# Dummy matmuls to keep TensorE warm across idle gaps, and an earlier start for the first shared-expert projection

A Trainium2 kernel in raw Bass, reviewed for correctness before it was run.

## The reference

~~~python
import numpy as np
import jax
import jax.numpy as jnp
def _softmax(x, axis=-1):
    return jax.nn.softmax(x, axis=axis)
def _gelu(x):
    return jax.nn.gelu(x, approximate=True)
def _silu(x):
    return jax.nn.silu(x)
def _sigmoid(x):
    return jax.nn.sigmoid(x)
def _layernorm(x, axis=-1, eps=1e-05):
    m = jnp.mean(x, axis=axis, keepdims=True)
    v = jnp.var(x, axis=axis, keepdims=True)
    return (x - m) / jnp.sqrt(v + eps)
def _scatter_add(tgt, idx, src, axis=0):
    return tgt.at[idx].add(src)
def _segment_sum(src, seg, n):
    return jax.ops.segment_sum(src, seg, n)
kernel_name = 'mk_adaln_d2_jaxref_r8_2d658a'
def setup_inputs(seed: int=0):
    np.random.seed(seed)
    _w = jnp.asarray
    def _L0_attn_setup():
        import jax, jax.numpy as jnp
        import numpy as np
        B, T, C = (8, 128, 256)
        def wkv(time_decay, time_first, k, v):
            w = -jnp.exp(time_decay)
            u = time_first
            b, t, c = k.shape
            k_t = jnp.transpose(k, (1, 0, 2))
            v_t = jnp.transpose(v, (1, 0, 2))
            def step(carry, kv):
                p, q, o = carry
                kt, vt = kv
                no = jnp.maximum(o, u + kt)
                A = jnp.exp(o - no)
                Bc = jnp.exp(u + kt - no)
                y = (A * p + Bc * vt) / (A * q + Bc)
                no2 = jnp.maximum(w + o, kt)
                A2 = jnp.exp(w + o - no2)
                B2 = jnp.exp(kt - no2)
                return ((A2 * p + B2 * vt, A2 * q + B2, no2), y)
            init = (jnp.zeros((b, c), k.dtype), jnp.zeros((b, c), k.dtype), jnp.full((b, c), -1e+38, k.dtype))
            _, y = jax.lax.scan(step, init, (k_t, v_t))
            return jnp.transpose(y, (1, 0, 2))
        key = jax.random.key(seed)
        k1, k2, k3, k4, k5 = jax.random.split(key, 5)
        x = jax.random.normal(k1, (B, T, C), dtype=jnp.float32)
        W_rvk = jax.random.normal(k2, (3 * C, C), dtype=jnp.float32) / np.sqrt(C).astype(np.float32)
        W_out = jax.random.normal(k3, (C, C), dtype=jnp.float32) / np.sqrt(C).astype(np.float32)
        time_decay = jax.random.normal(k4, (C,), dtype=jnp.float32) * 0.1
        time_first = jax.random.normal(k5, (C,), dtype=jnp.float32) * 0.1
        return {'x': x, 'W_rvk': W_rvk, 'W_out': W_out, 'time_decay': time_decay, 'time_first': time_first}
    _L0_attn_in = _L0_attn_setup()
    def _L0_ffn_setup():
        import jax, jax.numpy as jnp
        import numpy as np
        H = 256
        M = 176
        E = 32
        TOPK = 6
        G = 8
        TOPK_G = 4
        SH = 2
        B, S = (1, 128)
        key = jax.random.key(seed)
        ks = jax.random.split(key, 9)
        sc = 0.02
        return {'x': jax.random.normal(ks[0], (B, S, H), dtype=jnp.float32), 'w_router': jax.random.normal(ks[1], (H, E), dtype=jnp.float32) * sc, 'corr_bias': jax.random.normal(ks[2], (E,), dtype=jnp.float32) * 0.1, 'gate_w': jax.random.normal(ks[3], (E, H, M), dtype=jnp.float32) * sc, 'up_w': jax.random.normal(ks[4], (E, H, M), dtype=jnp.float32) * sc, 'down_w': jax.random.normal(ks[5], (E, M, H), dtype=jnp.float32) * sc, 'sh_gate_w': jax.random.normal(ks[6], (H, M * SH), dtype=jnp.float32) * sc, 'sh_up_w': jax.random.normal(ks[7], (H, M * SH), dtype=jnp.float32) * sc, 'sh_down_w': jax.random.normal(ks[8], (M * SH, H), dtype=jnp.float32) * sc}
    _L0_ffn_in = _L0_ffn_setup()
    _L0_c = _w((lambda *s: np.random.randn(*s).astype(np.float32) * 0.05)(2, 256))
    _L0_wmod = _w((lambda *s: np.random.randn(*s).astype(np.float32) * 0.05)(256, 6 * 256) * 256 ** (-0.5))
    def _L1_attn_setup():
        import jax, jax.numpy as jnp
        import numpy as np
        C_RGLRU = 8.0
        def _rg_lru(x, wa, ba, wx, bx, lam):
            r = jax.nn.sigmoid(jnp.einsum('bld,ed->ble', x, wa) + ba)
            i = jax.nn.sigmoid(jnp.einsum('bld,ed->ble', x, wx) + bx)
            log_a = -C_RGLRU * r * jax.nn.softplus(lam)
            a = jnp.exp(log_a)
            mult = jnp.sqrt(jnp.maximum(1.0 - jnp.exp(2.0 * log_a), 0.0))
            b = mult * (i * x)
            def combine(c1, c2):
                a1, b1 = c1
                a2, b2 = c2
                return (a1 * a2, a2 * b1 + b2)
            _, h = jax.lax.associative_scan(combine, (a, b), axis=1)
            return h
        key = jax.random.key(seed)
        ks = jax.random.split(key, 12)
        B, L, D, R = (4, 256, 256, 320)
        s_d = 1.0 / np.sqrt(D)
        s_r = 1.0 / np.sqrt(R)
        s_c = 1.0 / np.sqrt(R * 4)
        return {'x': jax.random.normal(ks[0], (B, L, D), jnp.float32), 'w1': jax.random.normal(ks[1], (R, D), jnp.float32) * s_d, 'b1': jnp.zeros((R,), jnp.float32), 'conv_w': jax.random.normal(ks[2], (R, R, 4), jnp.float32) * s_c, 'conv_b': jnp.zeros((R,), jnp.float32), 'wa': jax.random.normal(ks[3], (R, R), jnp.float32) * s_r, 'ba': jnp.zeros((R,), jnp.float32), 'wx': jax.random.normal(ks[4], (R, R), jnp.float32) * s_r, 'bx': jnp.zeros((R,), jnp.float32), 'lam': jax.random.uniform(ks[5], (R,), jnp.float32, 0.5, 2.0), 'w2': jax.random.normal(ks[6], (D, R), jnp.float32) * s_r, 'b2': jnp.zeros((D,), jnp.float32)}
    _L1_attn_in = _L1_attn_setup()
    def _L1_ffn_setup():
        import jax, jax.numpy as jnp
        import numpy as np
        B, S, D, H = (4, 256, 256, 1024)
        def fwht(x):
            orig_shape = x.shape
            n = orig_shape[-1]
            x = x.reshape(-1, n)
            h = 1
            while h < n:
                xb = x.reshape(-1, n // (2 * h), 2, h)
                a = xb[:, :, 0, :]
                b = xb[:, :, 1, :]
                x = jnp.stack([a + b, a - b], axis=2).reshape(-1, n)
                h *= 2
            scale = jnp.asarray(1.0 / np.sqrt(n), dtype=x.dtype)
            return (x * scale).reshape(orig_shape)
        key = jax.random.key(seed)
        kx, k1, k2, k3 = jax.random.split(key, 4)
        x = jax.random.normal(kx, (B, S, D), dtype=jnp.float32)
        W1 = jax.random.normal(k1, (H, D), dtype=jnp.float32) * (1.0 / np.sqrt(D))
        W2 = jax.random.normal(k2, (D, H), dtype=jnp.float32) * (1.0 / np.sqrt(H))
        W3 = jax.random.normal(k3, (H, D), dtype=jnp.float32) * (1.0 / np.sqrt(D))
        return {'x': x, 'W1': W1, 'W2': W2, 'W3': W3}
    _L1_ffn_in = _L1_ffn_setup()
    _L1_c = _w((lambda *s: np.random.randn(*s).astype(np.float32) * 0.05)(2, 256))
    _L1_wmod = _w((lambda *s: np.random.randn(*s).astype(np.float32) * 0.05)(256, 6 * 256) * 256 ** (-0.5))
    _d = {'L0_attn_x': _L0_attn_in['x'], 'L0_attn_W_rvk': _L0_attn_in['W_rvk'], 'L0_attn_W_out': _L0_attn_in['W_out'], 'L0_attn_time_decay': _L0_attn_in['time_decay'], 'L0_attn_time_first': _L0_attn_in['time_first'], 'L0_ffn_w_router': _L0_ffn_in['w_router'], 'L0_ffn_corr_bias': _L0_ffn_in['corr_bias'], 'L0_ffn_gate_w': _L0_ffn_in['gate_w'], 'L0_ffn_up_w': _L0_ffn_in['up_w'], 'L0_ffn_down_w': _L0_ffn_in['down_w'], 'L0_ffn_sh_gate_w': _L0_ffn_in['sh_gate_w'], 'L0_ffn_sh_up_w': _L0_ffn_in['sh_up_w'], 'L0_ffn_sh_down_w': _L0_ffn_in['sh_down_w'], 'L0_c': _L0_c, 'L0_wmod': _L0_wmod, 'L1_attn_w1': _L1_attn_in['w1'], 'L1_attn_b1': _L1_attn_in['b1'], 'L1_attn_conv_w': _L1_attn_in['conv_w'], 'L1_attn_conv_b': _L1_attn_in['conv_b'], 'L1_attn_wa': _L1_attn_in['wa'], 'L1_attn_ba': _L1_attn_in['ba'], 'L1_attn_wx': _L1_attn_in['wx'], 'L1_attn_bx': _L1_attn_in['bx'], 'L1_attn_lam': _L1_attn_in['lam'], 'L1_attn_w2': _L1_attn_in['w2'], 'L1_attn_b2': _L1_attn_in['b2'], 'L1_ffn_W1': _L1_ffn_in['W1'], 'L1_ffn_W2': _L1_ffn_in['W2'], 'L1_ffn_W3': _L1_ffn_in['W3'], 'L1_c': _L1_c, 'L1_wmod': _L1_wmod}
    _x0 = _d['L0_attn_x']
    _d['L0_attn_x'] = jax.random.normal(jax.random.fold_in(jax.random.key(seed), 1), (2, 512, 256), dtype=_x0.dtype)
    del _x0
    return _d
def reference(L0_attn_x, L0_attn_W_rvk, L0_attn_W_out, L0_attn_time_decay, L0_attn_time_first, L0_ffn_w_router, L0_ffn_corr_bias, L0_ffn_gate_w, L0_ffn_up_w, L0_ffn_down_w, L0_ffn_sh_gate_w, L0_ffn_sh_up_w, L0_ffn_sh_down_w, L0_c, L0_wmod, L1_attn_w1, L1_attn_b1, L1_attn_conv_w, L1_attn_conv_b, L1_attn_wa, L1_attn_ba, L1_attn_wx, L1_attn_bx, L1_attn_lam, L1_attn_w2, L1_attn_b2, L1_ffn_W1, L1_ffn_W2, L1_ffn_W3, L1_c, L1_wmod):
    def _L0_attn_ref(x, W_rvk, W_out, time_decay, time_first):
        import jax, jax.numpy as jnp
        import numpy as np
        B, T, C = (8, 128, 256)
        def wkv(time_decay, time_first, k, v):
            w = -jnp.exp(time_decay)
            u = time_first
            b, t, c = k.shape
            k_t = jnp.transpose(k, (1, 0, 2))
            v_t = jnp.transpose(v, (1, 0, 2))
            def step(carry, kv):
                p, q, o = carry
                kt, vt = kv
                no = jnp.maximum(o, u + kt)
                A = jnp.exp(o - no)
                Bc = jnp.exp(u + kt - no)
                y = (A * p + Bc * vt) / (A * q + Bc)
                no2 = jnp.maximum(w + o, kt)
                A2 = jnp.exp(w + o - no2)
                B2 = jnp.exp(kt - no2)
                return ((A2 * p + B2 * vt, A2 * q + B2, no2), y)
            init = (jnp.zeros((b, c), k.dtype), jnp.zeros((b, c), k.dtype), jnp.full((b, c), -1e+38, k.dtype))
            _, y = jax.lax.scan(step, init, (k_t, v_t))
            return jnp.transpose(y, (1, 0, 2))
        rvk = jnp.einsum('btc,dc->btd', x, W_rvk)
        r, v, k = jnp.split(rvk, 3, axis=-1)
        y = jax.nn.sigmoid(r) * wkv(time_decay, time_first, k, v)
        return jnp.einsum('btc,dc->btd', y, W_out)
    def _L0_ffn_ref(x, w_router, corr_bias, gate_w, up_w, down_w, sh_gate_w, sh_up_w, sh_down_w):
        import jax, jax.numpy as jnp
        import numpy as np
        H = 256
        M = 176
        E = 32
        TOPK = 6
        G = 8
        TOPK_G = 4
        SH = 2
        B, S = (1, 128)
        b, s, h = x.shape
        xf = x.reshape(-1, h)
        T = xf.shape[0]
        logits = xf @ w_router
        scores = jax.nn.sigmoid(logits)
        sfc = scores + corr_bias
        grp = sfc.reshape(T, G, E // G)
        top2, _ = jax.lax.top_k(grp, 2)
        group_scores = top2.sum(-1)
        _, gidx = jax.lax.top_k(group_scores, TOPK_G)
        group_mask = jax.nn.one_hot(gidx, G, dtype=jnp.float32).sum(axis=1) > 0
        score_mask = jnp.repeat(group_mask, E // G, axis=1)
        masked = jnp.where(score_mask, sfc, -jnp.inf)
        _, topk_idx = jax.lax.top_k(masked, TOPK)
        topk_w = jnp.take_along_axis(scores, topk_idx, axis=1)
        combine = jnp.zeros((T, E), dtype=x.dtype).at[jnp.arange(T)[:, None], topk_idx].add(topk_w)
        g = jnp.einsum('th,ehm->etm', xf, gate_w)
        u = jnp.einsum('th,ehm->etm', xf, up_w)
        eo = jnp.einsum('etm,emh->eth', jax.nn.silu(g) * u, down_w)
        routed = jnp.einsum('te,eth->th', combine, eo)
        shared = jax.nn.silu(xf @ sh_gate_w) * (xf @ sh_up_w) @ sh_down_w
        return (routed + shared).reshape(b, s, h)
    def _L1_attn_ref(x, w1, b1, conv_w, conv_b, wa, ba, wx, bx, lam, w2, b2):
        import jax, jax.numpy as jnp
        import numpy as np
        C_RGLRU = 8.0
        def _rg_lru(x, wa, ba, wx, bx, lam):
            r = jax.nn.sigmoid(jnp.einsum('bld,ed->ble', x, wa) + ba)
            i = jax.nn.sigmoid(jnp.einsum('bld,ed->ble', x, wx) + bx)
            log_a = -C_RGLRU * r * jax.nn.softplus(lam)
            a = jnp.exp(log_a)
            mult = jnp.sqrt(jnp.maximum(1.0 - jnp.exp(2.0 * log_a), 0.0))
            b = mult * (i * x)
            def combine(c1, c2):
                a1, b1 = c1
                a2, b2 = c2
                return (a1 * a2, a2 * b1 + b2)
            _, h = jax.lax.associative_scan(combine, (a, b), axis=1)
            return h
        h = jax.nn.silu(jnp.einsum('bld,rd->blr', x, w1) + b1)
        hc = h.transpose(0, 2, 1)
        hc = jax.lax.conv_general_dilated(hc, conv_w, window_strides=(1,), padding=[(3, 3)], rhs_dilation=(2,), dimension_numbers=('NCH', 'OIH', 'NCH'))
        hc = hc + conv_b[None, :, None]
        h = hc.transpose(0, 2, 1)
        h = _rg_lru(h, wa, ba, wx, bx, lam)
        return jnp.einsum('blr,dr->bld', h, w2) + b2
    def _L1_ffn_ref(x, W1, W2, W3):
        import jax, jax.numpy as jnp
        import numpy as np
        B, S, D, H = (4, 256, 256, 1024)
        def fwht(x):
            orig_shape = x.shape
            n = orig_shape[-1]
            x = x.reshape(-1, n)
            h = 1
            while h < n:
                xb = x.reshape(-1, n // (2 * h), 2, h)
                a = xb[:, :, 0, :]
                b = xb[:, :, 1, :]
                x = jnp.stack([a + b, a - b], axis=2).reshape(-1, n)
                h *= 2
            scale = jnp.asarray(1.0 / np.sqrt(n), dtype=x.dtype)
            return (x * scale).reshape(orig_shape)
        up_gate = jnp.einsum('bsd,hd->bsh', x, W1)
        up_lin = jnp.einsum('bsd,hd->bsh', x, W3)
        hidden = jax.nn.silu(up_gate) * up_lin
        hidden = fwht(hidden)
        out = jnp.einsum('bsh,dh->bsd', hidden, W2)
        return out
    x = L0_attn_x
    mod = (_silu(L0_c) @ L0_wmod).reshape(L0_c.shape[0], 6, 1, -1)
    sa, ca, ga, sb, cb, gb = (mod[:, 0], mod[:, 1], mod[:, 2], mod[:, 3], mod[:, 4], mod[:, 5])
    ga = (2 * (ga >= 0) - 1) * jnp.maximum(jnp.abs(ga), 0.25)
    gb = (2 * (gb >= 0) - 1) * jnp.maximum(jnp.abs(gb), 0.25)
    h = _layernorm(x, axis=-1) * (1 + ca) + sa
    x = x + ga * _L0_attn_ref(h, L0_attn_W_rvk, L0_attn_W_out, L0_attn_time_decay, L0_attn_time_first)
    h = _layernorm(x, axis=-1) * (1 + cb) + sb
    x = x + gb * _L0_ffn_ref(h, L0_ffn_w_router, L0_ffn_corr_bias, L0_ffn_gate_w, L0_ffn_up_w, L0_ffn_down_w, L0_ffn_sh_gate_w, L0_ffn_sh_up_w, L0_ffn_sh_down_w)
    mod = (_silu(L1_c) @ L1_wmod).reshape(L1_c.shape[0], 6, 1, -1)
    sa, ca, ga, sb, cb, gb = (mod[:, 0], mod[:, 1], mod[:, 2], mod[:, 3], mod[:, 4], mod[:, 5])
    ga = (2 * (ga >= 0) - 1) * jnp.maximum(jnp.abs(ga), 0.25)
    gb = (2 * (gb >= 0) - 1) * jnp.maximum(jnp.abs(gb), 0.25)
    h = _layernorm(x, axis=-1) * (1 + ca) + sa
    x = x + ga * _L1_attn_ref(h, L1_attn_w1, L1_attn_b1, L1_attn_conv_w, L1_attn_conv_b, L1_attn_wa, L1_attn_ba, L1_attn_wx, L1_attn_bx, L1_attn_lam, L1_attn_w2, L1_attn_b2)
    h = _layernorm(x, axis=-1) * (1 + cb) + sb
    x = x + gb * _L1_ffn_ref(h, L1_ffn_W1, L1_ffn_W2, L1_ffn_W3)
    return x
_drawn_inputs = setup_inputs
def setup_inputs(seed=0):
    import zlib
    import numpy as np
    out = dict(_drawn_inputs(seed))
    spreads = {'L1_attn_b1': (0.0, 2.0),
     'L1_attn_conv_b': (0.0, 2.0),
     'L1_attn_ba': (0.0, 2.0),
     'L1_attn_bx': (0.0, 2.0),
     'L1_attn_b2': (0.0, 1.755)}
    factors = {'L0_attn_time_decay': 8.0,
     'L0_attn_time_first': 8.0,
     'L0_ffn_w_router': 8.0,
     'L0_ffn_corr_bias': 8.0,
     'L0_ffn_gate_w': 8.0,
     'L0_ffn_up_w': 8.0,
     'L0_ffn_down_w': 8.0,
     'L0_ffn_sh_gate_w': 8.0,
     'L0_ffn_sh_up_w': 8.0,
     'L0_ffn_sh_down_w': 8.0,
     'L1_attn_wa': 37.569,
     'L1_attn_lam': 64.0,
     'L1_attn_w1': 3.303,
     'L1_attn_wx': 5.756}
    for name, (base, spread) in spreads.items():
        noise = np.random.default_rng([zlib.crc32(name.encode()), seed]).standard_normal(out[name].shape)
        drawn = base * np.exp(spread * noise) if base else spread * noise
        out[name] = jnp.asarray(drawn.astype(out[name].dtype))
    for name, factor in factors.items():
        out[name] = (out[name] * factor).astype(out[name].dtype)
    return out
~~~

## The kernel before

This version passed the check below.

Parts that the change does not touch are left out, as marked.

~~~python
from contextlib import ExitStack
import numpy as np
import concourse.bass as bass
from concourse import mybir
F32 = mybir.dt.float32
F32R = mybir.dt.float32r
F16 = mybir.dt.float16
BF16 = mybir.dt.bfloat16
I32 = mybir.dt.int32
U32 = mybir.dt.uint32
ALU = mybir.AluOpType
ACT = mybir.ActivationFunctionType
AX = mybir.AxisListType
P = 128
B = 2
S = 512
C = 256
CT = C // P
NT = B * S // P
TB = S // P
E = 32
G = 8
EG = E // G
TOPG = 4
TOPK = 6
M = 176
MH = M // 2
SHM = 2 * M
SHT = 3
SH_ROWS = [P, P, SHM - 2 * P]
SLOT_TILES = 80
QUADS = SLOT_TILES // 4
TAIL = 3
SURE_QUADS = B * S * TOPK // (4 * P)
R = 320
RT = 3
R_ROWS = [P, P, R - 2 * P]
TAPS = 4
PAD = 3
SW = S + 2 * PAD
CONV_K = [(i, 2 * k) for i in range(2) for k in range(TAPS)] + [(2, 0), (2, 4)]
H = 1024
HT = H // P
GATE_ORDER = ((3, 4), (0, 1, 2)), ((0, 1, 2), (3, 4))
GATE_PASSES = (0, 0, (0, 1)), (1, 0, (0, 1)), (0, 1, (0, 1)), (0, 0, (2,)), (1, 0, (2,))
EPS = 1e-5
BIG = 3.0e38
NONE = -1.0e30
START = -1.0e38
(P_TD, P_TF, P_B1, P_CB, P_BA, P_BX, P_LAM, P_C0, P_C1, P_TOK, P_J, P_ZERO) = (
    0, 2, 4, 7, 10, 13, 17, 20, 24, 28, 36, 37)
P_COLS = 40
K_ID, K_TRI, K_HAD, K_IOTA, K_THR = 0, P, 2 * P, 3 * P, 4 * P
K_COLS = 4 * P + G
SA, CA, GA, SB, CB, GB = range(6)
RVK_ORDER = ([(c, i) for c in range(CT) for i in range(3)], [(c, i) for i in (0, 2, 1) for c in range(CT)])
RVK_COUNT = [{i: 3 * CT * b + RVK_ORDER[b].index((c, i)) + 1 for i in range(3)} for b in range(B) for c in range(CT)]
def two_layers(nc, x_in, small, consts, wmod0, wmod1, w_rvk, w_out, w_router, corr_bias,
               w_gu, w_dn, w_shgu, w_shdn, w_1, w_conv, w_gates, w_2, w_f13, w_f2, out):
    mod_dram = [nc.dram_tensor(f"mod_dram{i}", (B, 6 * C), F32, kind="Internal").ap() for i in range(2)]
    modg_dram = nc.dram_tensor("modg_dram", (B, 3 * C), F32, kind="Internal").ap()
    h2_dram = nc.dram_tensor("h2_dram", (B * S, C), F32, kind="Internal").ap()
    x1_dram = nc.dram_tensor("x1_dram", (P, NT * C), F32, kind="Internal").ap()
    y_dram = nc.dram_tensor("y_dram", (SLOT_TILES * P, C), F32, kind="Internal").ap()
    with ExitStack() as ctx:
        def sb(name, shape, dt=F32):
            return ctx.enter_context(nc.sbuf_tensor(name, shape, dt))
# ... lines 68 to 72 left out
        def sem(name):
            return ctx.enter_context(nc.semaphore(name))
        bank = [ctx.enter_context(nc.psum_tensor(f"bank{i}", [P, 512], F32)) for i in range(8)]
        GUW, DNW = 4 * M, 2 * C
# ... lines 77 to 90 left out
        con = sb("con", [P, K_COLS])
        ident = con[:, K_ID:K_ID + P]
        norm, norm_at = sb_at("norm", [P, NT, C])
        shared_y = norm
        hT, hT_at = sb_at("hT", [P, CT, B * S])
        stats = sb("stats", [P, NT, 6])
        mv = sb("mv", [P, NT, 2])
# ... lines 98 to 103 left out
        gb0 = sb("gb0", [P, B, C])
        sh_mem, sh_mem_at = sb_at("sh_mem", [P, CT * 2 * SHM + SHT * C])
        shgu = sh_mem[:, 0:CT * 2 * SHM].rearrange("p (k n) -> p k n", k=CT)
        shdn = sh_mem[:, CT * 2 * SHM:].rearrange("p (k n) -> p k n", k=SHT)
        router = sb("router", [P, CT, E])
        cbias = sb("cbias", [P, E])
        TW = 4 * C + 2 * C + 2 * 2 * M + 2 * C + 2 * C
# ... lines 111 to 156 left out
        OS = 8
        onehot_s = sb("onehot_s", [P, OS, P], F16)
        OJ = TB * TOPK
# ... lines 160 to 167 left out
        EARLY = 14
        take = carve(DN0, EARLY * GUW)
        X = take(NT * C).rearrange("p (t c) -> p t c", t=NT)
# ... lines 171 to 173 left out
        O = take(S + 1)
        Q = take(S + 1)
        PP = take(S + 1)
# ... lines 177 to 182 left out
        YG = 4
        tiles = lambda v, n: v.rearrange("p (i n) -> p i n", i=n)
        def parts(name, n, k):
            w, l = take1(n, name + "l")
            return [tiles(v, k) for v in (w, l, take1(n, name + "h")[1])]
# ... lines 188 to 198 left out
        X2 = take1(NT * C).rearrange("p (t c) -> p t c", t=NT)
        w2w, w2l, w2h = parts("w2", RT * C, RT)
        gatew, gatel, gateh = parts("gate", RT * 2 * R, RT)
        f2w, f2l = [tiles(v, HT) for v in take1(HT * C, "f2l")]
        f2t, f2h = [tiles(v, HT) for v in take1(HT * C, "f2h")]
# ... lines 204 to 214 left out
        x_r = rounded("x_r", hT_at, CT, 2 * S)
        xh, xl, xw = x_r[:, :, 0:S], x_r[:, :, S:2 * S], hT[:, :, S:2 * S]
        hc = tiles(sh_mem[:, 0:RT * S], RT)
        h1w.append(sh_mem[:, RT * S:RT * S + SW])
# ... lines 219 to 224 left out
        sp = sb("sp", [P, 6, RT])
        par_in, rvk_in, wout_in, route_in, sh_in = [sem(n) for n in (
            "par_in", "rvk_in", "wout_in", "route_in", "sh_in")]
        wm0_in = [sem(f"wm0_in{n}") for n in range(3)]
        x_in_s = [sem(f"x_in{b}") for b in range(B)]
# ... lines 230 to 252 left out
        exparg_ready, exp_ready = sem("exparg_ready"), sem("exp_ready")
        sig_ready, den_ready, inverse_ready, v_used = [sem(n) for n in (
            "sig_ready", "den_ready", "inverse_ready", "v_used")]
        modg_ready = sem("modg_ready")
        yT_ready = sem("yT_ready")
        proj_done = sem("proj_done")
        x_done = sem("x_done")
        logit_done, score_ready = sem("logit_done"), sem("score_ready")
        mask_ready, rank_done = sem("mask_ready"), sem("rank_done")
# ... lines 262 to 265 left out
        gidx_ready = sem("gidx_ready")
        shps_done, shsil_ready, shhid_ready = sem("shps_done"), sem("shsil_ready"), sem("shhid_ready")
        shy_done, shy_ready = sem("shy_done"), sem("shy_ready")
        tx_done, xgT_ready, gu_done, sil_ready, hid_ready, th_done, hidT_ready, dn_done, y_ready = [
            sem(n) for n in ("tx_done", "xgT_ready", "gu_done", "sil_ready", "hid_ready", "th_done",
                             "hidT_ready", "dn_done", "y_ready")]
        tile_idx_ready, gathers_begun = sem("tile_idx_ready"), sem("gathers_begun")
        comb_done = sem("comb_done")
        w1_done, h1_ready, conv_done = sem("w1_done"), sem("h1_ready"), sem("conv_done")
        gates_done, gates_ready, a_ready, a2_ready, mult_ready, hs_ready = [sem(n) for n in (
# ... lines 276 to 301 left out
        def _(sp_):
# ... lines 303 to 313 left out
            sp_.dma_start(cbias[:, :], corr_bias).then_inc(route_in, 16)
            sp_.dma_start(shgu[:, :, :], w_shgu).then_inc(sh_in, 16)
            sp_.dma_start(shdn[:, :, :], w_shdn).then_inc(sh_in, 16)
            sp_.wait_ge(modrow_ready, 3)
            sp_.dma_start(mod_dram[0][:, SB * C:(SB + 1) * C], modrow0[:, SB * C:(SB + 1) * C]).then_inc(mod_out[0], 16)
# ... lines 319 to 333 left out
            for b in range(B):
                sp_.wait_ge(x_done, b + 1)
                sp_.dma_start(x1_dram[:, b * TB * C:(b + 1) * TB * C],
                              X[:, b * TB:(b + 1) * TB, :].rearrange("p t c -> p (t c)")).then_inc(x1_out, 16)
# ... lines 338 to 372 left out
            for k in range(0, HT, 4):
                sp_.dma_start(f2w[:, k:k + 4, :], w_f2[:, k:k + 4, :]).then_inc(f2_in, 16)
            sp_.dma_start(w2w, w_2).then_inc(w2_in, 16)
            sp_.wait_ge(modrow_ready, 6)
            sp_.dma_start(mod_dram[1], modrow1).then_inc(mod_out[1], 16)
            sp_.wait_ge(mod_out[1], 16)
            for i in range(2):
                sp_.wait_ge(y_out[i], 32 * last_q + 32)
            for b in range(B):
                src = mod_dram[1][b:b + 1, GA * C:(GA + 1) * C].to_broadcast([P, C])
                sp_.dma_start(ga1[:, b, :], src).then_inc(modB_in[1], 16)
            for i in range(RT):
                sp_.dma_start(gatew[:, i, :], w_gates[:, i, :]).then_inc(gate_in, 16)
            sp_.wait_ge(comb_done, NT)
            for b in range(B):
                src = mod_dram[1][b:b + 1, GB * C:(GB + 1) * C].to_broadcast([P, C])
                sp_.dma_start(gb1[:, b, :], src).then_inc(modB_in[1], 16)
            for k in range(CT):
                for h in range(2):
                    sp_.dma_start(f13w[:, k, h * H:(h + 1) * H], w_f13[:, k, h * H:(h + 1) * H]).then_inc(f13_in, 16)
            ov = out.rearrange("(t p) c -> p t c", p=P)
            for b in range(B):
                sp_.wait_ge(x_done, 2 * B + b + 1)
                sp_.dma_start(ov[:, b * TB:(b + 1) * TB, :], X2[:, b * TB:(b + 1) * TB, :]).then_inc(out_out, 16)
            sp_.wait_ge(out_out, 16 * B)
        @block.tensor
        def _(pe):
            def mod_rows(layer, ns):
                wm = (wm0, wm1)[layer]
                for n in ns:
                    if layer == 0:
                        pe.wait_ge(wm0_in[n], 16)
                    elif n == 0:
                        pe.wait_ge(wm1_in, 16 * CT)
                    for k in range(CT):
                        mm = pe.matmul(bank[2 + n][0:B, :], silc[:, 4 * layer + B * k:4 * layer + B * (k + 1)],
                                       wm[:, k, n * 512:(n + 1) * 512], start=(k == 0), stop=(k == CT - 1))
                    mm.then_inc(modps_done, 1)
            def mod_cols(chunks, row, rows):
                pe.wait_ge(modrow_ready, rows)
                for n in chunks:
                    for h in range(CT):
                        j = CT * n + h
                        mm = pe.transpose(bank[5][:, B * j:B * (j + 1)], row[:, j * P:(j + 1) * P], ident[0:B, 0:B])
                mm.then_inc(modT_done, 1)
            def transposes(n, b, wait_free, banks=(0, 1)):
                pe.wait_ge(norm_ready, n + 1)
                if wait_free is not None:
                    pe.wait_ge(*wait_free)
                for c in range(CT):
                    for t in range(TB):
                        mm = pe.transpose(bank[banks[c]][:, t * P:(t + 1) * P], norm[:, b * TB + t, c * P:(c + 1) * P], ident)
                    mm.then_inc(normT_done, 1)
            def project(src, w, ks, b, rows, banks=(0, 1)):
                for t in range(TB):
                    for k in range(ks):
                        mm = pe.matmul(bank[banks[t // 2]][:, (t % 2) * C:(t % 2 + 1) * C], src(k, t), w[0:rows[k], k, :],
                                       start=(k == 0), stop=(k == ks - 1))
                mm.then_inc(proj_done, 1)
            pe.wait_ge(par_in, 32)
            pe.wait_ge(silc_ready, 1)
            mod_rows(0, range(1))
            mod_cols((SA, CA), modrow0, 1)
            for b in range(B):
                transposes(b, b, (hT_ready, CT * b) if b else None)
                if b == 0:
                    mod_rows(0, range(1, 3))
                pe.wait_ge(hT_ready, CT * (b + 1))
                if b == 0:
                    pe.wait_ge(rvk_in, 16)
                    pe.wait_ge(modrow_ready, 3)
                for c, i in RVK_ORDER[b]:
                    if (b, c, i) == (0, 1, 0):
                        mod_cols((SB, CB), modrow0, 3)
                        pe.wait_ge(modcol_ready, 2)
                    m0 = (2 - i) * C + c * P
                    if b:
                        pe.wait_ge(*((exparg_ready, 3 * c + 3), (v_used, c + 1), (sig_ready, c + 1))[i])
                    for k in range(CT):
                        mm = pe.matmul(bank[2 + 3 * c + i][:, :], rvk[:, k, m0:m0 + P],
                                       hT[:, k, b * S:(b + 1) * S], start=(k == 0), stop=(k == CT - 1))
                    mm.then_inc(rvk_done, 1)
            pe.wait_ge(wout_in, 16)
            pe.wait_ge(hT_ready, CT * B)
            for b in range(B):
                pe.wait_ge(yT_ready, CT * (b + 1))
                project(lambda k, t: hT[:, k, b * S + t * P:b * S + (t + 1) * P], wout, CT, b, [P] * CT, ((0, 1), (2, 3))[b])
            pe.wait_ge(route_in, 32)
            for b in range(B):
                transposes(B + b, b, (x_done, b + 1))
                pe.wait_ge(hT_ready, CT * (B + b + 1))
                for t in range(b * TB, (b + 1) * TB):
                    for k in range(CT):
                        mm = pe.matmul(bank[6][:, t * E:(t + 1) * E], hT[:, k, t * P:(t + 1) * P], router[:, k, :],
                                       start=(k == 0), stop=(k == CT - 1))
            mm.then_inc(logit_done, 1)
            def shared_in(b, parts):
                for m, h in (divmod(i, 2) for i in parts):
                    c0 = h * SHM + m * P
                    for k in range(CT):
                        mm = pe.matmul(bank[2 + 2 * m + h][0:SH_ROWS[m], :], shgu[:, k, c0:c0 + SH_ROWS[m]],
                                       hT[:, k, b * S:(b + 1) * S], start=(k == 0), stop=(k == CT - 1))
                    mm.then_inc(shps_done, 1)
            def shared_out(b, banks, ts):
                for t in ts:
                    for k in range(SHT):
                        mm = pe.matmul(bank[banks[t // 2]][:, (t % 2) * C:(t % 2 + 1) * C],
                                       sh_hid[0:SH_ROWS[k], k, t * P:(t + 1) * P], shdn[0:SH_ROWS[k], k, :],
                                       start=(k == 0), stop=(k == SHT - 1))
                if ts[-1] == TB - 1:
                    mm.then_inc(shy_done, 1)
            pe.wait_ge(sh_in, 32)
            pe.wait_ge(yT_ready, CT * B)
            shared_in(0, range(3))
            pe.wait_ge(mask_ready, 1)
            m16 = mask16[:, :, :].rearrange("p t e -> p (t e)")
            pe.matmul(bank[0][:, 0:NT * E], tri16[:, :], m16, start=True, stop=False, skip_group_check=True)
            for d in range(1, NT):
                pe.matmul(bank[0][:, d * E:NT * E], ones16[:, :], m16[:, 0:(NT - d) * E], start=False,
                          stop=(d == NT - 1), skip_group_check=True)
            for t in range(NT):
                mm = pe.matmul(bank[1][:, 0:E], ones16[:, :], m16[:, t * E:(t + 1) * E], start=(t == 0), stop=(t == NT - 1))
            mm.then_inc(rank_done, 1)
            pe.wait_ge(score_ready, 1)
            shared_in(0, range(3, 2 * SHT))
            pe.wait_ge(ej_ready, 1)
            pe.transpose(bank[1][0:1, 256:256 + SLOT_TILES], ej[:, :], ident[0:SLOT_TILES, 0:SLOT_TILES]).then_inc(ejT_done, 1)
            pe.wait_ge(shhid_ready, SHT)
            shared_out(0, (2, 3), range(1))
            for n in range(NT * TOPK):
                if n % TOPK == 0:
                    pe.wait_ge(tile_token_ready, n // TOPK + 1)
                pe.wait_ge(onehot_ready, n + 1)
                pe.matmul(bank[1][:, 128:128 + SLOT_TILES + 1], onehot_s[:, n % OS, :], onehot_j[:, n % OJ, :],
                          start=(n == 0), stop=(n == NT * TOPK - 1)).then_inc(onehot_used, 1)
                t, k = divmod(n, TOPK)
                if k == TOPK - 1 and 1 <= t < TB:
                    shared_out(0, (2, 3), range(t, t + 1))
            def tx(q, r):
                pe.wait_ge(xg_in[r], 16 * (q + 1))
                for c in range(CT):
                    mm = pe.transpose(bank[r % 2][:, c * P:(c + 1) * P], xg[r][:, c * P:(c + 1) * P], ident)
                mm.then_inc(tx_done, 1)
            def gate_up(q, r, e):
                pe.wait_ge(xgT_ready, 4 * q + (r + 1))
                for k in range(CT):
                    mm = pe.matmul(bank[2 + r % 2][:, 0:2 * M], xgT[r % 2][:, k * P:(k + 1) * P],
                                   gu[:, bass.ds(e[k], 2 * M)], start=(k == 0), stop=(k == CT - 1))
                mm.then_inc(gu_done, 1)
            def th(q, r):
                pe.wait_ge(hid_ready, 4 * q + (r + 1))
                for k in range(2):
                    mm = pe.transpose(bank[4 + r % 2][0:MH, k * P:(k + 1) * P], hid[r % 2][:, k * MH:(k + 1) * MH], ident)
                mm.then_inc(th_done, 1)
            def down(q, r, e):
                pe.wait_ge(hidT_ready, 4 * q + (r + 1))
                if not early(q, r, 2):
                    pe.wait_ge(y_ready, 4 * q + (r - 1))
                for k in range(2):
                    mm = pe.matmul(bank[6 + r % 2][:, 0:C], hidT[r % 2][:, k * P:(k + 1) * P],
                                   dn[:, bass.ds(e[2 + k], C)], start=(k == 0), stop=(k == 1))
                mm.then_inc(dn_done, 1)
            regs = [pe.alloc_register(f"expert{i}") for i in range(5)]
            def blocks(i):
                e = pe.snap(regs[i], min_val=0, max_val=E - 1)
                return [pe.snap(e * GUW + k * 2 * M) for k in range(CT)] + [pe.snap(e * DNW + k * C) for k in range(2)]
            def quad(q, first=False):
                pe.load(regs[0:4], eoff[0:1, bass.ds(4 * q, 4)])
                e_prev, e_next = blocks(0), blocks(1)
                for r in range(4):
                    e_now = e_next
                    if r == 1:
                        pe.load(regs[4], eoff[0:1, bass.ds(4 * q + 4, 1)])
                    tx(*near(q, r, 1))
                    if not (first and r == 0):
                        th(*near(q, r, -1))
                    gate_up(q, r, e_now)
                    if r < 3:
                        e_next = blocks(r + 2)
                    if not (first and r == 0):
                        down(*near(q, r, -1), e_prev)
                    e_prev = e_now
            pe.wait_ge(eoff_ready, 1)
            pe.wait_ge(gidx_ready, 1)
            pe.wait_ge(shy_ready, 1)
            pe.wait_ge(gu_early, 16 * 2)
            pe.wait_ge(gu_late, 16 * 3)
            pe.wait_ge(dn_in, 16 * 4)
            last_q = load_last(pe)
            tx(0, 0)
            quad(0, first=True)
            with pe.Fori(1, SURE_QUADS) as q:
                quad(q)
            with pe.Fori(0, (QUADS + 1 - SURE_QUADS) // TAIL) as g:
                with pe.If(TAIL * g + SURE_QUADS <= last_q + 1):
                    with pe.Fori(0, TAIL) as i:
                        q = TAIL * g + i + SURE_QUADS
                        with pe.If(q <= last_q):
                            quad(q)
                        with pe.If(q == last_q + 1):
                            pe.load(regs[4], eoff[0:1, bass.ds(4 * q, 1)])
                            e = blocks(4)
                            th(*near(q, 0, -1))
                            down(*near(q, 0, -1), e)
                    pe.nop()
            pe.wait_ge(y_ready, 4 * last_q + 4)
            pe.wait_ge(xgT_ready, 4 * last_q + 5)
            shared_in(1, range(2 * SHT))
            pe.wait_ge(shhid_ready, 2 * SHT)
            mod_rows(1, range(3))
            shared_out(1, (0, 1), range(TB))
            mod_cols((SA, CA, SB, CB), modrow1, 6)
            pe.wait_ge(f2_in, 32)
            pe.wait_ge(modrow_ready, 6)
            for h in range(HT):
                mm = pe.matmul(bank[(6, 7, 2, 3)[h // 2]][:, (h % 2) * C:(h % 2 + 1) * C],
                               con[:, K_HAD:K_HAD + P], f2w[:, h, :], start=True, stop=True)
                if h % 2:
                    mm.then_inc(had_done, 1)
            def products(*groups):
                for i, (wi, xi) in enumerate(((0, 0), (1, 0), (0, 1))):
                    for dst, w, x, w_first, waits, done in groups:
                        for k, pair in enumerate(zip(w[wi], x[xi])):
                            for at, signal, count in waits.get(i, ()):
                                if at == k:
                                    pe.wait_ge(signal, count)
                            lhs, rhs = pair if w_first else pair[::-1]
                            mm = pe.matmul(dst, lhs, rhs, start=(i == 0 and k == 0), stop=(i == 2 and k == len(w[0]) - 1),
                                           skip_group_check=len(groups) > 1)
                        if i == 2 and done is not None:
                            mm.then_inc(done, 1)
            def both(h, l, get):
                return get(h), get(l)
            def hidden1(b):
                pe.wait_ge(had_ready, 4)
                pe.wait_ge(w1_high, 1)
# ... lines 609 to 612 left out
                products(*[(bank[2 + m][0:R_ROWS[m], :],
                            both(w1h, w1l, lambda v: [v[:, k, m * P:m * P + R_ROWS[m]] for k in range(CT)]),
                            both(xh, xl, lambda v: [v[:, k, :] for k in range(CT)]),
                            True, waits if m == 0 else {}, w1_done) for m in range(RT)])
            def conv(b, ms):
                pe.wait_ge(conv_high, 1)
                for m in ms:
# ... lines 620 to 624 left out
                    products((bank[(7, 5, 6)[m]][0:R_ROWS[m], :],
                              both(convh, convl, lambda v: [v[:, k, m * P:m * P + R_ROWS[m]] for k in range(len(CONV_K))]),
                              both(h1h, h1l, lambda v: [v[i][:, o:o + S] for i, o in CONV_K]),
                              True, waits if m == ms[0] else {}, conv_done))
            def gates(b):
                pe.wait_ge(gate_high, 1)
                waits = {(0, 0): [(hc_high, RT * b + 1)], (0, 1): [(hc_high, RT * b + 2)],
                         (1, 0): [(gate_low, 1)], (1, 1): [],
                         (2, 0): [(hc_low, RT * b + 1)], (2, 1): [(hc_low, RT * b + 2)],
                         (3, 2): [(hc_high, RT * b + 3), (hc_low, RT * b + 3)], (4, 2): []}
                for i, ms in enumerate(GATE_ORDER[b]):
                    if b == 0 and i:
                        pe.wait_ge(h1_whole, 2 * RT)
                    if b and i:
                        pe.wait_ge(hc_whole, RT * 2)
                    for p, (w, x, ks) in enumerate(GATE_PASSES):
                        for m in ms:
                            for k in ks:
                                if i == 0 and m == ms[0]:
                                    for signal, count in waits[p, k]:
                                        pe.wait_ge(signal, count)
                                mm = pe.matmul(bank[2 + m][:, :], (gateh, gatel)[w][:, k, m * P:(m + 1) * P],
                                               (hch, hcl)[x][:, k, :], start=(p == 0 and k == 0), stop=(p == 4),
                                               skip_group_check=True)
                            if p == 4:
                                mm.then_inc(gates_done, 1)
            def project3(data, w, free, waits, ts=range(TB)):
                if free:
                    pe.wait_ge(*free)
                for t in ts:
                    products((bank[t // 2][:, (t % 2) * C:(t % 2 + 1) * C], w, data(t), False,
                              waits if t == ts[0] else {}, proj_done if t == TB - 1 else None))
            def recur_out(b, free):
                pe.wait_ge(ones_ready, 1)
                pe.wait_ge(w2_high, 1)
                rows = (P, P, R_ROWS[2] + 1)
                project3(lambda t: both(hsh, hsl, lambda v: [v[0:rows[k], k, t * P:(t + 1) * P] for k in range(RT)]),
                         both(w2h, w2l, lambda v: [v[0:rows[k], k, :] for k in range(RT)]), free,
                         {0: [(k, hs_high, RT * b + k + 1) for k in range(RT)], 1: [(0, w2_low, 1)],
                          2: [(k, hs_low, RT * b + k + 1) for k in range(RT)]})
            def ffn_in(b, hs_):
                x = both(xh, xl, lambda v: [v[:, k, :] for k in range(CT)])
                for pair in [(h,) for h in hs_] if hs_[0] else [(0, 1)] + [(h,) for h in hs_[2:]]:
                    n = HT * b + pair[-1]
                    if n >= 3:
                        pe.wait_ge(fhid_ready, n - 2)
                    waits = {0: [(0, f13_high, CT)] + [(k, hT_ready, CT * (6 + b) + k + 1) for k in range(CT)],
                             1: [(0, f13_low, CT)], 2: [(k, hT_low, CT * (2 + b) + k + 1) for k in range(CT)]}
                    products(*[(bank[2 + 2 * ((HT * b + h) % 3) + up][:, :],
                                both(f13h, f13l, lambda v: [v[:, k, up * H + h * P:up * H + (h + 1) * P] for k in range(CT)]),
                                x, True, waits if h == 0 and up == 0 else {}, fps_done) for h in pair for up in range(2)])
            def ffn_out(b, free, ts):
                waits = {0: [(0, f2_high, 1)] + [(k, fhid_high, HT * b + k + 1) for k in range(HT)],
                         1: [(0, f2_low, 1)], 2: [(k, fhid_low, HT * b + k + 1) for k in range(HT)]}
                project3(lambda t: both(fhh, fhl, lambda v: [v[:, k, t * P:(t + 1) * P] for k in range(HT)]),
                         both(f2h, f2l, lambda v: [v[:, k, :] for k in range(HT)]), free, waits if ts[0] == 0 else {}, ts)
            transposes(4, 0, (shy_ready, 2))
            hidden1(0)
            conv(0, range(RT))
            transposes(5, 1, (hT_whole, CT))
            hidden1(1)
            gates(0)
            conv(1, range(2))
            recur_out(0, (hT_whole, CT * 2))
            conv(1, range(2, RT))
            gates(1)
            transposes(6, 0, (x_done, 3))
            pe.wait_ge(gates_ready, 2 * RT * B)
            ffn_in(0, range(6))
            recur_out(1, (hT_whole, CT * 3))
            ffn_in(0, range(6, HT))
            ffn_out(0, (x_done, 4), range(2))
            transposes(7, 1, (fhid_ready, HT), (4, 5))
            ffn_out(0, None, range(2, TB))
            pe.wait_ge(hT_whole, CT * 4)
            ffn_in(1, range(HT))
            ffn_out(1, (x_done, 5), range(TB))
        @block.scalar
        def _(act):
            step, settle = counter(act, act_step)
            act.wait_ge(par_in, 32)
            act.activation(silc[:, :], par[:, P_C0:P_C0 + 8], ACT.Silu).then_inc(silc_ready, 1)
            step(act.activation(wneg[:, :], par[:, P_TD:P_TD + CT], ACT.Exp))
            settle()
            step(act.activation(wneg[:, :], wneg[:, :], ACT.Copy, scale=-1.0))
            def modulated(n, b, layer, sh, sc, banks=(0, 1)):
                if n in (0, 2, 4):
                    act.wait_ge(modcol_ready, n // 2 + 1)
                if layer == 1:
                    for dst, done in (([xh[:, c, :] for c in range(CT)], hT_ready),
                                      ([xw[:, c, :] for c in range(CT)], hT_whole)):
                        for c in range(CT):
                            if done is hT_ready:
                                act.wait_ge(normT_done, CT * n + c + 1)
                            act.activation(dst[c], bank[banks[c]][:, :], ACT.Identity,
                                           bias=modcol[:, layer, CT * sh + c, b:b + 1],
                                           scale=modcol[:, layer, CT * sc + c, b:b + 1]).then_inc(done, 1)
                    return
                for c in range(CT):
                    act.wait_ge(normT_done, CT * n + c + 1)
                    dst = hT[:, c, b * S:(b + 1) * S]
                    act.activation(dst, bank[c][:, :], ACT.Identity, bias=modcol[:, layer, CT * sh + c, b:b + 1],
                                   scale=modcol[:, layer, CT * sc + c, b:b + 1]).then_inc(hT_ready, 1)
            def exps(u):
                r, m = rz[u % 2], mz[u % 2]
                act.wait_ge(exparg_ready, 3 * u + 1)
                act.activation(t1[u % 2], t1[u % 2], ACT.Exp, bias=wneg[:, u % CT:u % CT + 1]).then_inc(exp_ready, 1)
                act.wait_ge(exparg_ready, 3 * u + 2)
                act.activation(t2[u % 2], t2[u % 2], ACT.Exp).then_inc(exp_ready, 1)
                act.wait_ge(exparg_ready, 3 * u + 3)
# ... lines 735 to 740 left out
            def receptances(b):
                for u in range(CT * b, CT * (b + 1)):
                    act.wait_ge(rvk_done, RVK_COUNT[u][2])
                    if b:
                        act.wait_ge(yT_ready, u - 1)
                    act.activation(sig[u % 2], bank[2 + 3 * (u % CT) + 2][:, :], ACT.Sigmoid).then_inc(sig_ready, 1)
            def inverses(u):
                act.wait_ge(den_ready, u + 1)
                step(act.activation(t1[u % 2], rz[u % 2], ACT.Ln))
                settle()
# ... lines 751 to 769 left out
            def shared_silu(b, extra=None):
                for m in range(SHT):
                    n = SHT * b + m
                    act.wait_ge(shps_done, 2 * n + 1)
                    if n:
                        act.wait_ge(shhid_ready, n)
                    act.activation(sh_sil[0:SH_ROWS[m], :], bank[2 + 2 * m][0:SH_ROWS[m], :], ACT.Silu)\
                       .then_inc(shsil_ready, 1)
                    if extra and m == 0:
# ... lines 779 to 859 left out
            def gate_sigmoids(b):
                if b:
                    act.wait_ge(proj_done, 3)
                else:
                    act.wait_ge(comb_done, NT)
                order = sum(GATE_ORDER[b], ())
                outs = ((rS[:, 0, :], 0, P_BA, 0), (rS[:, 1, :], 1, P_BA + 1, 0),
# ... lines 867 to 929 left out
        def _(pool):
# ... lines 931 to 984 left out
            def pick(t, choices=range(TOPK)):
                if t >= YG:
                    pool.wait_ge(comb_done, t - YG + 1)
                for k in choices:
                    pool.indirect_dma_start(out=yg[t % YG][:, k, :], out_offset=None, in_=y_dram,
# ... lines 990 to 1010 left out
        def _(dve):
# ... lines 1012 to 1057 left out
            def residual(x, b, gate, done, free, tmp, banks=(0, 1)):
# ... lines 1059 to 1064 left out
                for h in range(2):
                    v = x[:, b * TB + 2 * h:b * TB + 2 * h + 2, :]
                    ins = tt(v, v, tmp[h].rearrange("p (t c) -> p t c", t=2), ALU.add)
                ins.then_inc(x_done, 1)
                dve.wait_ge(x_done, free)
            def row_copies(ns):
                for n in ns:
# ... lines 1072 to 1098 left out
            def sums(u):
# ... lines 1100 to 1111 left out
                settle()
                tt(r, r, m, ALU.add).then_inc(den_ready, 1)
                tt(m, m, v, ALU.mult).then_inc(v_used, 1)
                dve.wait_ge(v_used, u + 1)
                step(tt(a2_, a2_, m, ALU.add))
            def outputs(u):
                b, c = divmod(u, CT)
                inv, num, r = t1[u % 2], t2[u % 2], rz[u % 2]
                dve.wait_ge(inverse_ready, u + 1)
# ... lines 1121 to 1126 left out
                dve.wait_ge(rvk_done, 3 * CT * (b + 1))
                stt(hT[:, c, b * S:(b + 1) * S], num, -1.0, inv, ALU.mult, ALU.mult).then_inc(yT_ready, 1)
            exponents(0)
            exponents(1)
# ... lines 1131 to 1139 left out
            tmp0 = [t1[0], t2[0]]
            dve.wait_ge(yT_ready, CT * B - 1)
            dve.wait_ge(modB_in[0], 16 * 4 * B)
            residual(X, 0, modB0[:, 0, 0:C], 1, 1, tmp0)
            for t in range(TB):
                norm_stats(t, X)
            outputs(3)
            layer_norm(2, X, stats_done=True)
            dve.wait_ge(yT_ready, CT * B)
            residual(X, 1, modB0[:, 1, 0:C], 2, 2, tmp0, (2, 3))
            layer_norm(3, X)
# ... lines 1151 to 1202 left out
            def shared_hidden(b, ms):
                for m in ms:
                    n = SHT * b + m
                    dve.wait_ge(shsil_ready, n + 1)
                    dve.wait_ge(shps_done, 2 * n + 2)
                    k = SH_ROWS[m]
                    tt(sh_hid[0:k, m, :], sh_sil[0:k, :], bank[3 + 2 * m][0:k, :], ALU.mult).then_inc(shhid_ready, 1)
            shared_hidden(0, range(1))
# ... lines 1211 to 1285 left out
            last_q = load_last(dve)
            quad(0, first=True)
            with dve.Fori(1, SURE_QUADS) as q:
                quad(q)
# ... lines 1290 to 1324 left out
            def combine(*ts):
# ... lines 1326 to 1336 left out
                for t in ts:
                    settle(last - len(ts) + 1 + ts.index(t))
                    tt(X2[:, t, :], X2[:, t, :], shared_y[:, t, :], ALU.add).then_inc(comb_done, 1)
                dve.wait_ge(comb_done, ts[-1] + 1)
            def gated_input(b):
                dve.wait_ge(a2_ready, RT * (b + 1))
# ... lines 1343 to 1431 left out
            norm_stats(3, X2)
            layer_norm(4, X2, stats_done=True)
            weight_low(convl, convw, convh, (conv_high, 1), conv_low)
            input_low(4)
# ... lines 1436 to 1443 left out
            norm_stats(7, X2)
            layer_norm(5, X2, stats_done=True)
            dve.tensor_copy(hsl[64:65, 2, :], par[64:65, P_ZERO:P_ZERO + 1].to_broadcast([1, S]))
            dve.tensor_copy(hsh[64:65, 2, :], onesE[64:65, 0:1].to_broadcast([1, S])).then_inc(ones_ready, 1)
# ... lines 1448 to 1543 left out
def kernel(**inputs):
# ... lines 1545 to 1548 left out
    args = [nc.dram_tensor(n, a.shape, mybir.dt.from_np(a.dtype), kind="ExternalInput").ap() for n, a in arrays.items()]
    out = nc.dram_tensor("out", (B * S, C), F32, kind="ExternalOutput").ap()
# ... lines 1551 to 1554 left out
~~~

## The change

The change aims to stop the TensorE clock from falling back to half rate while the engine waits on DVE and ACT. A helper, `keep_busy`, issues identity matmuls into PSUM columns that hold no live data. It runs before the second output projection, before the expert loop and before the first transposes of layer 1. The first two shared-expert matmul groups also move between the two router halves, so TensorE works while the second half is normalised.

~~~diff
--- before.py
+++ after.py
@@ -422,8 +422,11 @@
                 for c in range(CT):
                     for t in range(TB):
                         mm = pe.transpose(bank[banks[c]][:, t * P:(t + 1) * P], norm[:, b * TB + t, c * P:(c + 1) * P], ident)
                     mm.then_inc(normT_done, 1)
+            def keep_busy(n, dst):
+                for _ in range(n):
+                    pe.matmul(dst, ident, ident, start=True, stop=True)
             def project(src, w, ks, b, rows, banks=(0, 1)):
                 for t in range(TB):
                     for k in range(ks):
                         mm = pe.matmul(bank[banks[t // 2]][:, (t % 2) * C:(t % 2 + 1) * C], src(k, t), w[0:rows[k], k, :],
@@ -454,37 +457,42 @@
                     mm.then_inc(rvk_done, 1)
             pe.wait_ge(wout_in, 16)
             pe.wait_ge(hT_ready, CT * B)
             for b in range(B):
+                if b:
+                    pe.wait_ge(den_ready, CT * B)
+                    keep_busy(18, bank[4][:, 256:256 + P])
                 pe.wait_ge(yT_ready, CT * (b + 1))
                 project(lambda k, t: hT[:, k, b * S + t * P:b * S + (t + 1) * P], wout, CT, b, [P] * CT, ((0, 1), (2, 3))[b])
             pe.wait_ge(route_in, 32)
+            def shared_in(b, parts):
+                for m, h in (divmod(i, 2) for i in parts):
+                    c0 = h * SHM + m * P
+                    for k in range(CT):
+                        mm = pe.matmul(bank[2 + 2 * m + h][0:SH_ROWS[m], :], shgu[:, k, c0:c0 + SH_ROWS[m]],
+                                       hT[:, k, b * S:(b + 1) * S], start=(k == 0), stop=(k == CT - 1))
+                    mm.then_inc(shps_done, 1)
             for b in range(B):
                 transposes(B + b, b, (x_done, b + 1))
                 pe.wait_ge(hT_ready, CT * (B + b + 1))
                 for t in range(b * TB, (b + 1) * TB):
                     for k in range(CT):
                         mm = pe.matmul(bank[6][:, t * E:(t + 1) * E], hT[:, k, t * P:(t + 1) * P], router[:, k, :],
                                        start=(k == 0), stop=(k == CT - 1))
+                if b == 0:
+                    pe.wait_ge(x_done, 2)
+                    pe.wait_ge(sh_in, 32)
+                    shared_in(0, range(2))
             mm.then_inc(logit_done, 1)
-            def shared_in(b, parts):
-                for m, h in (divmod(i, 2) for i in parts):
-                    c0 = h * SHM + m * P
-                    for k in range(CT):
-                        mm = pe.matmul(bank[2 + 2 * m + h][0:SH_ROWS[m], :], shgu[:, k, c0:c0 + SH_ROWS[m]],
-                                       hT[:, k, b * S:(b + 1) * S], start=(k == 0), stop=(k == CT - 1))
-                    mm.then_inc(shps_done, 1)
             def shared_out(b, banks, ts):
                 for t in ts:
                     for k in range(SHT):
                         mm = pe.matmul(bank[banks[t // 2]][:, (t % 2) * C:(t % 2 + 1) * C],
                                        sh_hid[0:SH_ROWS[k], k, t * P:(t + 1) * P], shdn[0:SH_ROWS[k], k, :],
                                        start=(k == 0), stop=(k == SHT - 1))
                 if ts[-1] == TB - 1:
                     mm.then_inc(shy_done, 1)
-            pe.wait_ge(sh_in, 32)
-            pe.wait_ge(yT_ready, CT * B)
-            shared_in(0, range(3))
+            shared_in(0, range(2, 3))
             pe.wait_ge(mask_ready, 1)
             m16 = mask16[:, :, :].rearrange("p t e -> p (t e)")
             pe.matmul(bank[0][:, 0:NT * E], tri16[:, :], m16, start=True, stop=False, skip_group_check=True)
             for d in range(1, NT):
@@ -551,8 +559,9 @@
                         e_next = blocks(r + 2)
                     if not (first and r == 0):
                         down(*near(q, r, -1), e_prev)
                     e_prev = e_now
+            keep_busy(14, bank[7][:, 0:P])
             pe.wait_ge(eoff_ready, 1)
             pe.wait_ge(gidx_ready, 1)
             pe.wait_ge(shy_ready, 1)
             pe.wait_ge(gu_early, 16 * 2)
@@ -677,8 +686,10 @@
                 waits = {0: [(0, f2_high, 1)] + [(k, fhid_high, HT * b + k + 1) for k in range(HT)],
                          1: [(0, f2_low, 1)], 2: [(k, fhid_low, HT * b + k + 1) for k in range(HT)]}
                 project3(lambda t: both(fhh, fhl, lambda v: [v[:, k, t * P:(t + 1) * P] for k in range(HT)]),
                          both(f2h, f2l, lambda v: [v[:, k, :] for k in range(HT)]), free, waits if ts[0] == 0 else {}, ts)
+            pe.wait_ge(comb_done, TB - 1)
+            keep_busy(18, bank[7][:, 0:P])
             transposes(4, 0, (shy_ready, 2))
             hidden1(0)
             conv(0, range(RT))
             transposes(5, 1, (hT_whole, CT))
~~~

## The check

The check is the build for the chip, then a run in the instruction-level simulator with its race detector on. The run must end, and the outputs must be finite and agree with the reference within bounds. The ways it can end:

A. it passes
B. a data race: two accesses to the same memory (SBUF, PSUM or DRAM) that nothing orders, a PSUM bank conflict among them
C. a semaphore race: a wait that different increments can meet, or an increment or clear that is not ordered with a wait and can change what the wait sees
D. deadlock or hang: instructions wait on each other for ever, whether the build finds the cycle, the simulator stops, or the run times out
E. NaN or inf turns up in an output or on the way
F. wrong values: finite, but they differ from the reference by more than the check allows
G. a read of memory that was never written or still holds another tile's data, or an access out of bounds
H. the build refuses the kernel: no space, an operand or instruction that the hardware rules do not allow, or a check of the builder such as low-precision accumulation
I. the chip stops the program with an error

## The review, before the run

The Trainium skill's TensorE page says the array drops to 1.2 GHz after about 3.4 µs of idling, so the aim is sound. The dummy results are never read. What can break is a PSUM bank that still has a reader, or one of the new waits.

**Deadlock.** Each new wait is weaker than a wait that TensorE already had at nearly the same point.
- `den_ready >= 4` is implied by the following `yT_ready >= 4`. All `sums` calls precede the visible `residual(X, 0, ...)`, and `proj_done` 1 is already given.
- `x_done >= 2` was already the guard of `transposes(3, 1, ...)`. The second residual needs `proj_done` 2 and `yT_ready` 4, both earlier.
- `comb_done >= 3` is implied by `norm_ready >= 5`, which the next transpose needs.
- `sh_in` is filled by SP directly after `cbias`, with no wait between them.

**Moved `shared_in(0, range(2))`.** It writes banks 2 and 3, which held `project(1)`.
- Their reader is `residual(X, 1, ..., (2, 3))`, whose last add increments `x_done` to 2. The new `pe.wait_ge(x_done, 2)` covers it.
- Its operand `hT[:, k, 0:S]` is covered by `hT_ready >= 6`.
- `mm` inside `shared_in` is local, so `mm.then_inc(logit_done, 1)` still hangs on the last router matmul of b=1.
- `shps_done` still totals six for b=0 in the same order: 2, then 1, then 3.

**keep_busy(14, bank[7]) before the quads.** Bank 7 last held shared part 5 (m=2, h=1), read by `shared_hidden`. `pe.wait_ge(shhid_ready, SHT)` comes earlier on TensorE. The next writer is `down(0, 1)` on the same engine. Safe.

**keep_busy(18, bank[4][:, 256:384]).** Bank 4 holds the receptance of u=2 (b=1, c=0, i=2), read by ACT's Sigmoid in `receptances(1)`. The wait is on `den_ready` 4, not `sig_ready` 3.
- It is safe if ACT runs `receptances(1)` before `exps(3)`. Then sigmoid, `exp_ready`, `sums(3)` and `den_ready` form a chain.
- If ACT runs `exps(3)` first, nothing orders the read with the dummy write, unless DVE's `outputs(2)` precedes `sums(3)`.
- The ACT call order is left out. For b=1, `RVK_ORDER` puts r before v, and `receptances` carries its own `yT_ready` wait. Both suggest the sigmoids come first.

**keep_busy(18, bank[7][:, 0:P]) before `transposes(4, ...)`.** This place deserves the least trust.
- The Hadamard products were just written to banks `(6, 7, 2, 3)[h // 2]`, so columns 0:128 of bank 7 belong to h=2.
- They are copied out under `had_ready`, and TensorE waits `had_ready >= 4` only later, in `hidden1`.
- The new wait is `comb_done >= 3`, a DVE semaphore. If DVE evacuates the four banks before `combine(2)`, or waits there on `had_ready`, the order holds.
- If ACT evacuates them with no such link, this is an unordered read and write of one bank. The copies would probably have finished in time, but a race detector would still object.
- Bank 4 would have been free under the visible `modrow_ready >= 6`.
- The author adds redundant waits elsewhere (`modrow_ready, 6` twice), so the later `had_ready` wait does not prove that the earlier order is missing.

**Build and numerics.** `ident` is loaded under `par_in >= 32`. The output is fp32 [128,128] inside one bank, with start and stop both set, and no accumulation group is open in bank 4 or 7 at any of the three sites. Later users of those columns are TensorE groups that begin with `start=True`. No live value changes if the two bank orders hold, so NaN, wrong values and unwritten reads have no other source.

**Semaphores.** `den_ready` and `comb_done` have one incrementing engine each and only grow. No clear was added.

The two doubtful banks rest on call orders in omitted code. The explicit `x_done` guard on the moved projection shows that bank reuse was considered in this change.

A 0.56, B 0.36, C 0.01, D 0.02, E 0.01, F 0.02, G 0.01, H 0.01, I 0.00

Forecast: A

## The result

The version failed with a data race.

~~~text
PsumBankConflict: PSUM bank conflict (core 0): Activation READ(bank7) and the earlier PE WRITE(bank7) both use PSUM bank 7, partitions 0-31, and nothing orders them: the earlier instruction is PE instruction #726 and engine Activation is only synchronized with PE instructions through #715. Two engines may not access one 2048-byte PSUM bank within the same 32-partition quadrant at the same time, reads included and whether or not their bytes overlap (here partitions 0-127 on PE and 0-127 on Activation): the bank is one single-ported RAM per partition and the hardware does not arbitrate. On trn2 the NEFF runs to completion and NRT reports TRAINIUM_NC_ERROR_TYPE_PSUM_COLLISION (NRT_EXEC_COMPLETED_WITH_ERR, code 1004), a colliding read can return corrupted data and a colliding Activation or DVE write is mostly dropped; measured for every pairing of a PE write, an Activation read or write and a DVE read or write in one block, clean across quadrants and across banks. Order the two with a semaphore wait, or put them on different banks. (neuron-cc's scheduler fences such pairs, in a pass concourse does not run; Tile serializes the accesses to each PSUM bank.)
Prior Instruction I-1312 :  PE Matmult out=[dt.float32@bank7_set:[[512, 128], [1, 128]]] in=[dt.float32@con_set:[[520, 128], [1, 128]], dt.float32@con_set:[[520, 128], [1, 128]]] start_tensor_calc=True stop_tensor_calc=True tile_size=(128, 128) tile_position=(0, 0) 
Current Instruction I-2537 : ACT Activation wait:S[had_done]>=2 out=[dt.float32@arena_set+19616:[[38912, 128], [1, 512]]] in=[dt.float32@bank7_set:[[512, 128], [1, 512]], 0, 1, 0] func=ActivationFunctionType.Copy  update:S[had_ready]++1
~~~

## The repair

A later version passed the same check. Against the failing version:

~~~diff
--- before.py
+++ after.py
@@ -682,19 +682,19 @@
                     products(*[(bank[2 + 2 * ((HT * b + h) % 3) + up][:, :],
                                 both(f13h, f13l, lambda v: [v[:, k, up * H + h * P:up * H + (h + 1) * P] for k in range(CT)]),
                                 x, True, waits if h == 0 and up == 0 else {}, fps_done) for h in pair for up in range(2)])
             def ffn_out(b, free, ts):
                 waits = {0: [(0, f2_high, 1)] + [(k, fhid_high, HT * b + k + 1) for k in range(HT)],
                          1: [(0, f2_low, 1)], 2: [(k, fhid_low, HT * b + k + 1) for k in range(HT)]}
                 project3(lambda t: both(fhh, fhl, lambda v: [v[:, k, t * P:(t + 1) * P] for k in range(HT)]),
                          both(f2h, f2l, lambda v: [v[:, k, :] for k in range(HT)]), free, waits if ts[0] == 0 else {}, ts)
             pe.wait_ge(comb_done, TB - 1)
-            keep_busy(18, bank[7][:, 0:P])
+            keep_busy(18, bank[4][:, 256:256 + P])
             transposes(4, 0, (shy_ready, 2))
             hidden1(0)
             conv(0, range(RT))
             transposes(5, 1, (hT_whole, CT))
             hidden1(1)
             gates(0)
             conv(1, range(2))
             recur_out(0, (hT_whole, CT * 2))
             conv(1, range(2, RT))
~~~

## Why

**The fault.** The change added two lines before the first transposes of layer 1:

`pe.wait_ge(comb_done, TB - 1)`
`keep_busy(18, bank[7][:, 0:P])`

Bank 7 still held live data there. A little earlier, TensorE multiplies the Hadamard matrix by `f2w[:, h, :]` into `bank[(6, 7, 2, 3)[h // 2]][:, (h % 2) * C:(h % 2 + 1) * C]`. For h = 2 and h = 3, `h // 2` is 1, which selects bank 7: h = 2 fills columns 0 to 255 and h = 3 fills columns 256 to 511. `had_done` rises after each odd h, so it reaches 2 when bank 7 is complete.

The tool message names the reader: an ACT Copy of all 512 columns of bank 7, which waits `had_done>=2` and then increments `had_ready`. In the printed code the signal that tells TensorE this copy is finished is `had_ready`. Its wait for that is `pe.wait_ge(had_ready, 4)` in `hidden1`, after the dummy matmuls.

The wait that does stand before them, `comb_done >= 3`, counts DVE's combine steps. The checker found that it does not place ACT's copy before the dummy writes.

**Identifying the writer.** Both inputs of the reported matmul are `con_set` with row pitch 520 (`K_COLS` = 4·128 + 8) and 128 columns. It has start and stop both set. That is `pe.matmul(dst, ident, ident, start=True, stop=True)`; a Hadamard product would have `f2w` as one input.

The 14 dummies into bank 7 before the expert loop precede the Hadamard products on TensorE, so `had_done` 2 would cover them. The last call remains. If #715 is the h = 3 product, four products (h = 4 to 7) follow, and the 18 dummies start at #720 or a number or two later, depending on whether waits are numbered. #726 lies among them either way.

**Order of events.** The message calls the PE write the earlier access. In that order a dummy had already replaced columns 0 to 127 of the h = 2 product with the identity when ACT came to copy them. The run stopped on the bank conflict, so no wrong output was seen.

**The repair.** One line changes: the target becomes `bank[4][:, 256:256 + P]`. TensorE has already closed bank 4 there:
- The use in `shared_in(1, ...)` (m = 1, h = 0) is covered by `pe.wait_ge(shhid_ready, 2 * SHT)`.
- `mod_rows(1, range(3))` writes `bank[2 + n]`, so n = 2 uses bank 4. `pe.wait_ge(modrow_ready, 6)` covers its readers.
- The next writer is `hidden1(0)` with m = 2, on the same engine.

For the other banks no such wait is printed at that point. Banks 0 and 1 hold `shared_out(1, ...)` until `shy_ready` 2. Banks 2, 3, 6 and 7 hold Hadamard products until `had_ready`. Bank 5 holds the transposes of `mod_cols`, and no wait on their reader is visible there.

The repair cures the fault: the dummies no longer share a bank with a pending reader. The moved `shared_in`, the other two `keep_busy` calls and the `den_ready`, `x_done` and `comb_done` waits are not touched by it. The repaired version passed with them in place, so they did not cause the failure. Waiting `had_ready >= 4` before the dummies in bank 7 would also give the missing order, at the price of a later start (not run). It would hang if any of the four copies stood behind work that waits for `transposes(4, ...)`, and the order of ACT's work is left out.

**Not settled.** The evidence does not show how many dummies ran before the copy, or why ACT was late. It also does not show whether the output would have left the bounds had the run continued.

## On a chip

It can fail there too. The Trainium skill's page "PSUM — Partial Sum Buffer" says that a TensorE write and a ScalarE read in one bank and quadrant at the same time raise `PSUM_COLLISION` (status 1004), and that the read can return wrong data. Even with no overlap in time, the code lets the dummies replace columns 0 to 127 of the h = 2 Hadamard product before ACT copies it, which would give wrong weights with no error.

## The review in hindsight

The review named the cause but chose another letter. It wrote of the last `keep_busy` "This place deserves the least trust", found that columns 0:128 of bank 7 belong to h=2, and saw that TensorE "waits `had_ready >= 4` only later". It even proposed bank 4, which is the repair. The engine that empties bank 7 and the body of `combine` are left out, so the missing link could not be proved from the code.

Two steps had no evidence behind them. "The copies would probably have finished in time" was a guess at timing, and the message has the dummy write first; but the same sentence went on, rightly, that a race detector would still object, so it did not argue for a pass. "The explicit `x_done` guard on the moved projection shows that bank reuse was considered in this change" infers safety at one site from care at another, and orders nothing.

The printed code gave a firmer reading. The only wait between the Hadamard loop and the dummies is on `comb_done`, none of the printed lines ties it to `had_ready`, and the wait on the evacuation's own signal comes after the new write. That should have put B ahead of A.

## What to carry to other kernels

When filler work is added that writes PSUM, list all eight banks at that point, with the last writer, the pending reader and the wait on the writing engine that proves the reader done. A result nobody reads is still a write: it can destroy live columns, and it conflicts by bank and quadrant even on columns that do not overlap. If the evacuation's own semaphore is waited on only after the new write, treat the bank as occupied, and do not let a wait on another engine's counter stand in for it unless the code shows that this counter cannot rise before the evacuation is done.
